# Modulated transformer layers with causal grouped-query attention and routed feed-forward experts

A Trainium2 kernel in raw Bass, and a series of changes to it. Each change is traced through the code, then its result is given.

The kernel normalises and modulates the input per batch, runs causal attention with 32 query heads over 8 key/value heads, and then steps through the segments of feed-forward and head chunks listed in `SEGMENTS`. Each engine has its own instruction stream in one block, and every hand-over between engines is an explicit semaphore wait on a count. In `attend`, each batch has 16 units of four heads: PE writes scores into banks 0 to 3, DVE subtracts the row maximum, PE transposes, ACT takes the exponential into `probsT`, and PE multiplies by `v1`, whose last column of ones gives the row sum. Banks 6 and 7 hold the weighted sums that DVE's `normalise` divides, while banks 4 and 5 carry the next batch's projections and the transposed heads. Weights stream through two-slot buffers such as `wmod` and `w_in`, and many matrix products use high and low parts to keep precision.

## The inputs

The reference program's inputs, by name, type and shape:

~~~text
L0_attn_x: float32 [4, 256, 512]
L0_attn_wq: float32 [512, 512]
L0_attn_wk: float32 [512, 128]
L0_attn_wv: float32 [512, 128]
L0_attn_wo: float32 [512, 512]
L0_ffn_gate_w: float32 [16, 512]
L0_ffn_w_gate_up: float32 [16, 256, 512]
L0_ffn_w_down: float32 [16, 512, 128]
L0_ffn_shared_w_gate_up: float32 [1024, 512]
L0_ffn_shared_w_down: float32 [512, 512]
L0_c: float32 [4, 512]
L0_wmod: float32 [512, 3072]
L1_attn_Wq: float32 [4096, 512]
L1_attn_bq: float32 [4096]
L1_attn_Wk: float32 [1024, 512]
L1_attn_bk: float32 [1024]
L1_attn_Wv: float32 [1024, 512]
L1_attn_bv: float32 [1024]
L1_attn_Wo: float32 [512, 4096]
L1_attn_M: float32 [8, 128, 128]
L1_attn_z: float32 [8, 128]
L1_ffn_gate_w: float32 [1376, 512]
L1_ffn_up_w: float32 [1376, 512]
L1_ffn_down_w: float32 [512, 1376]
L1_ffn_gate_scale: float32 []
L1_ffn_up_scale: float32 []
L1_ffn_down_scale: float32 []
L1_c: float32 [4, 512]
L1_wmod: float32 [512, 3072]
~~~

## The kernel

This version passes the check below. Parts that the changes do not touch are left out, as marked.

~~~python
from contextlib import ExitStack
import numpy as np
import concourse.bass as bass
from concourse import mybir
FP = mybir.dt.float32
FR = mybir.dt.float32r
BF = mybir.dt.bfloat16
U32 = mybir.dt.uint32
ALU = mybir.AluOpType
ACT = mybir.ActivationFunctionType
AX = mybir.AxisListType
P = 128
D = 512
KC = D // P
B, S = 4, 256
T = B * S
HALF = T // 2
TH = HALF // P
NH, NKV, HD = 32, 8, 16
REP = NH // NKV
VW = HD + 1
QKV = NH * HD + 2 * NKV * HD
STACK = 4 * HD
PAIRS = NH // 2
E = 16
SHARED = 4
H1 = 8
G1 = 4
FF = 1376
FFN_W = KC * 2 * P + D
UP_W = KC * 2 * P
MZ = KC * P
MZ_W = P + 2
HEAD_W = KC * P + MZ_W + G1 * D
EPS = 1e-5
DEN_EPS = 1e-6
NEG = -1e30
MOD_CH = 6
MOD_BANK = (0, 1, 2, 3, 6, 7, 4, 5, 6, 0, 1, 2)
FFN0, HEADS, FFN1 = range(3)
N_STEPS = {FFN0: SHARED + E, HEADS: H1, FFN1: (FF + P - 1) // P}
SEGMENTS = []
# ... lines 43 to 48 left out
LAST_STEP = _at - 1
UNITS = 2 * NKV
TURN_Q1 = 1
TURN_XN = 3
PROJECT = (5, 7)
TURN_Q0 = 9
def steps(eng, base, n, body):
    pairs = (n - 3) // 2
    body(base, 0, 0)
    body(base + 1, 0, 1)
    with eng.Fori(0, pairs) as i:
        body(base + 2, i, None)
        body(base + 3, i, None)
    for s in range(2 + 2 * pairs, n):
        body(base + s, 0, s)
def build(nc, d):
    ctx = ExitStack()
    with ctx:
        def sem(name):
            return ctx.enter_context(nc.semaphore(name))
        def sb(name, shape, dt=FP, where=ctx):
            return where.enter_context(nc.sbuf_tensor(name, shape, dt))
# ... lines 71 to 120 left out
        q_stack = sb("q_stack", [P, 2, PAIRS, P], FR, early)
        k_stack = sb("k_stack", [P, NKV // 2, S], FR, early)
        shifted = sb("shifted", [P, 2, REP, S], FP, early)
        probsT = sb("probsT", [P, 2, 2, REP * P], FP, early)
        early.close()
        w_in = sb("w_in", [P, 2, HEAD_W])
# ... lines 127 to 138 left out
        rden = sb("rden", [P, 2, 2])
        logits = sb("logits", [P, TH, E])
        top8 = sb("top8", [P, TH, 8])
        top_at = sb("top_at", [P, TH, 8], U32)
        top_f = sb("top_f", [P, TH, 2])
        gap = sb("gap", [P, TH])
        e2 = sb("e2", [P, TH])
        w1 = sb("w1", [P, TH])
        w2 = sb("w2", [P, TH])
        pick1 = sb("pick1", [P, TH, E])
        pick2 = sb("pick2", [P, TH, E])
        combT = sb("combT", [E, HALF])
        gate1b = sb("gate1b", [P, B, D])
        gates = sb("gates", [P, 2, B, D])
        heads_out = xn[:, 2:4, :]
        ps = ctx.enter_context(nc.psum_tensor("ps", [P, 8, 512], FP))
        x_in = [sem(f"x_in{h}") for h in range(2)]
        small_in = sem("small_in")
        late_in = sem("late_in")
        wqkv_arrived = sem("wqkv_arrived")
        wo_arrived = sem("wo_arrived")
        wmod_in = [sem(f"wmod_in{r}") for r in range(2)]
        w_arrived = [sem(f"w_arrived{r}") for r in range(2)]
        ones_stored = sem("ones_stored")
        comb_stored = sem("comb_stored")
        share_in = [sem(f"share_in{r}") for r in range(2)]
        out_stored = sem("out_stored")
        const_zero = sem("const_zero")
        const_ready = sem("const_ready")
        const_bf = sem("const_bf")
        ones_ready = sem("ones_ready")
        silu_c_done = sem("silu_c_done")
        mod_mm = sem("mod_mm")
        row_ev = sem("row_ev")
        mod_turned = sem("mod_turned")
# ... lines 174 to 189 left out
        wqkv_lo_done = sem("wqkv_lo_done")
        qkv_mm = sem("qkv_mm")
        qkv_hi_done = sem("qkv_hi_done")
        qkv_lo_done = sem("qkv_lo_done")
        q_turned = sem("q_turned")
        q_ev = sem("q_ev")
        k_turned = sem("k_turned")
        k_ev = sem("k_ev")
        v_ev = sem("v_ev")
        scored = sem("scored")
        max_done = sem("max_done")
        shift_done = sem("shift_done")
        probs_turned = sem("probs_turned")
        exp_done = sem("exp_done")
        pv_done = sem("pv_done")
        rsum_done = sem("rsum_done")
        heads_ev = sem("heads_ev")
        heads_turned = sem("heads_turned")
        heads_hi = sem("heads_hi")
        heads_taken = sem("heads_taken")
        proj_done = sem("proj_done")
        addend_done = sem("addend_done")
        resid_done = sem("resid_done")
        logits_mm = sem("logits_mm")
        router = sem("router")
        gap_done = sem("gap_done")
        e2_done = sem("e2_done")
        comb_done = sem("comb_done")
        comb_turned = sem("comb_turned")
        comb_ev = sem("comb_ev")
        group_pair = sem("group_pair")
        group_sum = sem("group_sum")
        up_hi = sem("up_hi")
        up_lo = sem("up_lo")
        down_hi = sem("down_hi")
        down_lo = sem("down_lo")
        up_done = sem("up_done")
        down_done = sem("down_done")
        silu_done = sem("silu_done")
        scaled_done = sem("scaled_done")
# ... lines 230 to 244 left out
        def cols_count(l, q):
            return 4 * l + (0, 1, None, 2, 3)[q]
        def mod_used(at):
            l, q = at // MOD_CH, at % MOD_CH
            return (gate_row_done, 2 * l + (1 if q == 2 else 2)) if q in (2, 5) else \
                (mod_turned, cols_count(l, q) + 1)
        def half_tiles(half):
            return range(half * TH, (half + 1) * TH)
        def kind_of(a):
            return next(k for k, _, base, n in SEGMENTS if base <= a < base + n)
        def ffn_count(a):
            return a if a < HEAD0 else a - 2 * H1
        def chunk_of(a, i):
            kind, _, base, _ = next(s for s in SEGMENTS if s[2] <= a < s[2] + s[3])
            return kind, a - base + 2 * i
        @block.sync
        def _(sp):
            for l in range(2):
                sp.dma_start(cond[:, l], d["cond"][l]).then_inc(small_in, 16)
            for j in range(2):
                sp.dma_start(wmod[:, j], d["wmod"][0, j]).then_inc(wmod_in[j], 16)
            for h in range(2):
                sp.dma_start(x[:, h * TH:(h + 1) * TH], d["x"][:, h * TH:(h + 1) * TH]).then_inc(x_in[h], 16)
            sp.dma_start(wqkv_in[:], d["wqkv"]).then_inc(wqkv_arrived, 16)
            sp.dma_start(wo_in[:], d["wo"]).then_inc(wo_arrived, 16)
            sp.dma_start(gw[:], d["gate_w"]).then_inc(late_in, 16)
            sp.dma_start(bq[:], d["bq"]).then_inc(late_in, 16)
            sp.dma_start(scales[:], d["scales"].to_broadcast([P, 3])).then_inc(late_in, 16)
            sp.wait_ge(ones_ready, 1)
            sp.dma_start(d["comb"][0:SHARED, :].rearrange("s (r t) -> s r t", t=P),
                         ones_row[:].unsqueeze(1).to_broadcast([SHARED, T // P, P])).then_inc(ones_stored, 16)
            for j in range(2, 2 * MOD_CH):
                sp.wait_ge(mod_mm, j - 1)
                sp.dma_start(wmod[:, j % 2], d["wmod"][j // MOD_CH, j % MOD_CH]).then_inc(wmod_in[j % 2], 16)
            def load(a, i, s):
                if a == 0:
                    sp.wait_ge(proj_done, 2)
                if a >= 2:
                    sp.wait_ge(down_lo, a - 1 + 2 * i)
                kind, c = chunk_of(a, i)
                width = HEAD_W if kind == HEADS else FFN_W
                sp.dma_start(w_in[:, a % 2, 0:width], d["chunks"][kind][c]).then_inc(w_arrived[a % 2], 16)
            for _, _, base, n in SEGMENTS:
                steps(sp, base, n, load)
            for h in range(2):
                sp.wait_ge(resid_done, 7 + h)
                sp.dma_start(d["out"][:, h * TH:(h + 1) * TH], x[:, h * TH:(h + 1) * TH]).then_inc(out_stored, 16)
            sp.wait_ge(out_stored, 32)
        @block.gpsimd
        def _(pool):
            g = nc.gpsimd
            g.memset(ident[:], 0.0).then_inc(const_zero, 1)
            g.memset(causal[:], 0.0).then_inc(const_zero, 1)
            g.memset(minus_half[:], -0.5).then_inc(const_zero, 1)
# ... lines 299 to 301 left out
            g.iota(iota_e[:], pattern=[[1, E]], base=0, channel_multiplier=0,
                   allow_small_or_imprecise_dtypes=True).then_inc(const_zero, 1)
            pool.wait_ge(const_zero, 6)
            g.affine_select(out=ident[:], in_=ident[:], compare_op=ALU.not_equal, fill=1.0,
                            base=0, pattern=[[-1, P]], channel_multiplier=1).then_inc(const_ready, 1)
            g.affine_select(out=causal[:], in_=causal[:], compare_op=ALU.is_ge, fill=NEG,
# ... lines 308 to 310 left out
            def ln_root(n):
                h = slice(n * TH, (n + 1) * TH)
                var, root = (mv0[:, h, 1], rstd0[:, h]) if n < 2 else (mv[:, :, 1], rstd[:])
                pool.wait_ge(ln_stats, n + 1)
                g.tensor_scalar(var_eps[:], var, EPS, 1.0, ALU.add, ALU.mult).then_inc(ln_eps, 1)
                pool.wait_ge(ln_eps, n + 1)
                g.tensor_tensor(root, var_eps[:], minus_half[:], ALU.pow).then_inc(ln_rstd, 1)
            def rest_of_batch(c):
                pool.wait_ge(act_hi_done, c + 1)
                g.tensor_tensor(xa_lo[:], h32[:, 0], xa_hi[:].bitcast(FP), ALU.subtract).then_inc(act_lo_done, 1)
            def rest_of_act(m):
                b = m % B
                pool.wait_ge(act_hi_done, m + 1)
                cols = slice(b * S, (b + 1) * S)
                g.tensor_tensor(act_lo[:, :, cols], h32[:, m % 2], act_hi[:, :, cols].bitcast(FP),
                                ALU.subtract).then_inc(act_lo_done, 1)
# ... lines 327 to 358 left out
                def body(a, i, s):
                    if a < LAST_STEP:
                        rest_of_weights(a + 1, i)
                    if s in (0, 1) and seg < 5:
                        rest_of_act(6 + 2 * seg + s)
# ... lines 364 to 367 left out
        def _(act):
            a_ = nc.scalar
            act.wait_ge(small_in, 2 * 16)
            a_.activation(silu_c[:], cond[:], ACT.Silu).then_inc(silu_c_done, 1)
            def take_row(at):
                act.wait_ge(mod_mm, at + 1)
                if at >= 2:
                    done, count = mod_used(at - 2)
                    act.wait_ge(done, count)
                a_.activation(mod_row[:, at % 2], ps[0:B, MOD_BANK[at], :], ACT.Copy).then_inc(row_ev, 1)
            def split_act(m):
                b = m % B
                act.wait_ge(h32_done, m + 1)
                a_.activation(act_hi[:, :, b * S:(b + 1) * S], h32[:, m % 2], ACT.Copy).then_inc(act_hi_done, 1)
            def split_batch(c):
                act.wait_ge(h32_done, c + 1)
                a_.activation(xa_hi[:], h32[:, 0], ACT.Copy).then_inc(act_hi_done, 1)
            def split_qkv(c, j):
                act.wait_ge(qkv_mm, 2 * c + (j + 1))
                a_.activation(q_parts[:, j, :, 0::2, :], ps[:, 4, :].rearrange("p (h e) -> p h e", e=HD)
                              .unsqueeze(2).to_broadcast([P, NH, 2, HD]), ACT.Copy)
                k = ps[:, 5, 0:P].rearrange("p (g e) -> p g e", e=HD)
                a_.activation(k_parts[:, j, :, 0:2, :], k.unsqueeze(2).to_broadcast([P, NKV, 2, HD]),
                              ACT.Copy).then_inc(qkv_hi_done, 1)
            def take_q(c, iblk):
                act.wait_ge(q_turned, 4 * c + (2 * iblk + 1))
                a_.activation(q_stack[:, iblk, 0:PAIRS // 2, :], ps[:, 4:6, :], ACT.Copy).then_inc(q_ev, 1)
            def take_k(c):
                act.wait_ge(k_turned, c + 1)
                a_.activation(k_stack[:, 0:2, :].rearrange("p g t -> p (g t)"), ps[:, 4, :], ACT.Copy).then_inc(k_ev, 1)
            take_row(0)
            take_row(1)
            act.wait_ge(wqkv_arrived, 16)
            a_.activation(wqkv_hi[:], wqkv_in[:], ACT.Copy).then_inc(wqkv_hi_done, 1)
            split_batch(0)
            act.wait_ge(wo_arrived, 16)
            a_.activation(wo_hi[:], wo_in[:], ACT.Copy).then_inc(wqkv_hi_done, 1)
            split_qkv(0, 0)
            split_qkv(0, 1)
            act.wait_ge(const_ready, 1)
            act.wait_ge(wqkv_lo_done, 2)
            take_q(0, 0)
            take_k(0)
            for at in range(2, MOD_CH):
                take_row(at)
            act.wait_ge(late_in, 3 * 16)
            a_.activation(gw_hi[:], gw[:], ACT.Copy).then_inc(gw_split, 1)
            def attend(b, more):
                for n in range(UNITS):
                    nj = n // NKV + 1
                    act.wait_ge(probs_turned, UNITS * b + (n + 1))
                    if n >= 2:
                        act.wait_ge(pv_done, UNITS * b + (n - 1))
                    a_.activation(probsT[:, n % 2, 0:nj, :], ps[:, 2 * (n % 2):2 * (n % 2) + nj, :], ACT.Exp,
                                  scale=float(HD) ** -0.5).then_inc(exp_done, 1)
                    if n + 1 == TURN_Q1:
                        take_q(b, 1)
                    if more and n + 1 == TURN_XN:
                        split_batch(b + 1)
                    for j in range(2):
                        if more and n + 1 == PROJECT[j]:
                            split_qkv(b + 1, j)
                    if more and n + 1 == TURN_Q0:
                        take_q(b + 1, 0)
                    if more and n + 1 == UNITS - 1:
                        take_k(b + 1)
                act.wait_ge(heads_turned, b + 1)
                a_.activation(act_hi[:, :, b * S:(b + 1) * S] if isinstance(b, int) else act_hi[:, :, bass.ts(b, S)],
                              ps[:, 4:6, :].rearrange("p c (m s) -> p (c m) s", s=S),
                              ACT.Copy).then_inc(heads_hi, 1)
            with act.Fori(0, B - 1) as b:
                attend(b, True)
            attend(B - 1, False)
            def gate_rows(c):
                dst = gate1b[:] if c == 3 else gates[:, c % 2]
                act.wait_ge(gate_mm, c + 1)
                if c == 2:
                    act.wait_ge(resid_done, 2)
                a_.activation(dst, ps[:, 0:4, :], ACT.Copy).then_inc(gate_ev, 1)
            gate_rows(0)
            for at in range(MOD_CH, MOD_CH + 3):
                take_row(at)
# ... lines 450 to 456 left out
            def split_up(a, i):
                kind, r = kind_of(a), a % 2
                used = MZ + MZ_W if kind == HEADS else UP_W
                act.wait_ge(w_arrived[r], 16 * (a // 2 + 1) + 16 * i)
                if a >= 2:
                    act.wait_ge(up_done, a - 1 + 2 * i)
                a_.activation(w_hi[:, r, 0:used], w_in[:, r, 0:used], ACT.Copy).then_inc(up_hi, 1)
            def split_down(a, i):
                kind, r = kind_of(a), a % 2
                at = MZ + MZ_W if kind == HEADS else UP_W
                if kind == HEADS:
                    act.wait_ge(group_sum, a - HEAD0 + 1 + 2 * i)
                if a >= 2:
                    act.wait_ge(down_done, a - 1 + 2 * i)
                a_.activation(w_hi[:, r, UP_W:UP_W + D], w_in[:, r, at:at + D], ACT.Copy).then_inc(down_hi, 1)
            def split_inner(a, i):
                if a >= 2:
                    act.wait_ge(down_done, a - 1 + 2 * i)
                a_.activation(inner_hi[:, a % 2], inner[:, a % 2], ACT.Copy).then_inc(inner_hi_done, 1)
            def route(h):
                act.wait_ge(gap_done, h + 1)
                a_.activation(e2[:], gap[:], ACT.Exp).then_inc(e2_done, 1)
                act.wait_ge(comb_turned, h + 1)
                if h == 1:
                    act.wait_ge(comb_stored, 16)
                a_.activation(combT[:], ps[0:E, 3, :], ACT.Copy).then_inc(comb_ev, 1)
                act.wait_ge(comb_ev, h + 1)
                act.dma_start(d["comb"][SHARED:SHARED + E, h * HALF:(h + 1) * HALF], combT[:]).then_inc(comb_stored, 16)
                act.wait_ge(comb_stored, 16 * (h + 1))
            def ffn_step(a, i, half, layer0):
                r = a % 2
                if layer0:
# ... lines 489 to 491 left out
                    act.dma_start(share[:, r], d["comb"][bass.ds(c, 1), half * HALF:(half + 1) * HALF]
                                  .to_broadcast([P, HALF])).then_inc(share_in[r], 16)
                k = ffn_count(a)
                act.wait_ge(up_done, a + 1 + 2 * i)
                if k >= 2:
                    act.wait_ge(inner_done, k - 1 + 2 * i)
                gate_scale = one[:, 0:1] if layer0 else scales[:, 0:1]
                a_.activation(silu[:, r], ps[:, 2 * r, :], ACT.Silu, scale=gate_scale).then_inc(silu_done, 1)
                act.wait_ge(inner_done, k + 1 + 2 * i)
                split_inner(a, i)
            def head_step(a, i, s):
                r, k = a % 2, a - HEAD0
                if s != 0:
                    act.wait_ge(ret_turned, retrieved_before(a) + 2 * i)
                    act.wait_ge(down_done, a - 2 + 2 * i)
                    a_.activation(inner_hi[:, 1 - r], ps[:, 2 * (1 - r), :], ACT.Copy).then_inc(inner_hi_done, 1)
                act.wait_ge(below_done, k + 1 + 2 * i)
                if k >= 1:
                    act.wait_ge(sig_done, k + 2 * i)
                a_.activation(silu[:, 0], below[:], ACT.Exp).then_inc(elu_done, 1)
                act.wait_ge(sig_done, k + 1 + 2 * i)
                if k >= 1:
                    act.wait_ge(up_done, a + 2 * i)
                a_.activation(sig_hi[:], sig[:], ACT.Copy).then_inc(sig_hi_done, 1)
            def retrieved_before(a):
                return a - HEAD0
            def last_retrieved(a):
                act.wait_ge(ret_turned, a - HEAD0 + 1)
                act.wait_ge(down_done, a - 1)
                a_.activation(inner_hi[:, a % 2], ps[:, 2 * (a % 2), :], ACT.Copy).then_inc(inner_hi_done, 1)
            split_up(0, 0)
            split_down(0, 0)
# ... lines 524 to 527 left out
                def body(a, i, s):
                    if a < LAST_STEP:
                        split_up(a + 1, i)
                    if kind == HEADS:
                        head_step(a, i, s)
                    else:
                        ffn_step(a, i, half, kind == FFN0)
                    if a < LAST_STEP:
                        split_down(a + 1, i)
                    if s in (0, 1) and seg < 5:
                        split_act(6 + 2 * seg + s)
# ... lines 539 to 542 left out
        def _(dve):
            v = nc.vector
            links = [0]
            def link(ins):
                links[0] += 1
                ins.then_inc(router, 1)
                dve.wait_ge(router, links[0])
            dve.wait_ge(const_ready, 3)
            v.tensor_copy(ident_r[:], ident[:])
            v.tensor_copy(ident_bf[:], ident[:])
            v.tensor_copy(causal_bf[:], causal[:]).then_inc(const_bf, 1)
            def mod_columns(l, q):
                dve.wait_ge(mod_turned, cols_count(l, q) + 1)
                v.tensor_scalar(modc[:, l, q * KC:(q + 1) * KC, :],
                                ps[:, MOD_BANK[MOD_CH * l + q], 0:KC * B].rearrange("p (m b) -> p m b", b=B),
                                1.0 if q in (1, 4) else 0.0, None, ALU.add).then_inc(mod_cols, 1)
            def make_gate(l, w):
                at = MOD_CH * l + (2, 5)[w]
                dve.wait_ge(row_ev, at + 1)
                if l == 1:
                    dve.wait_ge(gate_mm, w + 1)
                row = mod_row[:, at % 2]
                link(v.tensor_scalar(sign[:], row, 0.0, 2.0, ALU.is_ge, ALU.mult))
                gate = gate_row[:, w]
                link(v.scalar_tensor_tensor(gate, sign[:], -1.0, row, ALU.add, ALU.mult))
                link(v.tensor_scalar(gate, gate, 0.25, None, ALU.max))
                v.scalar_tensor_tensor(gate, sign[:], -1.0, gate, ALU.add, ALU.mult).then_inc(gate_row_done, 1)
                dve.wait_ge(gate_row_done, 2 * l + w + 1)
            def norm(n):
                tiles = half_tiles(n % 2)
                if n < 2:
                    dve.wait_ge(x_in[n % 2], 16)
                for j, t in enumerate(tiles):
                    v.bn_stats(stats[:, j, :], x[:, t, :]).then_inc(ln_tmp, 1)
# ... lines 577 to 588 left out
            def norm_batch(c):
                for j in range(2):
                    t = bass.ds(2 * c + j, 1)
                    ins = v.tensor_scalar(xn[:, j:j + 1, :], x[:, t, :], mv0[:, t, 0], rstd0[:, t],
                                          ALU.subtract, ALU.mult)
                ins.then_inc(xn0_done, 1)
            def modulate_batch(c):
                dve.wait_ge(turned, c + 1)
                dve.wait_ge(act_lo_done, c)
                for k in range(KC):
                    src = ps[:, 4 + k // 2, (k % 2) * S:(k % 2 + 1) * S]
                    ins = v.tensor_scalar(h32[:, 0, k, :], src, modc[:, 0, KC + k, bass.ds(c, 1)],
                                          modc[:, 0, k, bass.ds(c, 1)], ALU.mult, ALU.add)
                ins.then_inc(h32_done, 1)
            def rest_of_qkv(c, j):
                dve.wait_ge(qkv_hi_done, 2 * c + (j + 1))
                q = ps[:, 4, :].rearrange("p (h e) -> p h e", e=HD)
                v.tensor_tensor(q_parts[:, j, :, 1::2, :], q.unsqueeze(2).to_broadcast([P, NH, 2, HD]),
                                q_parts[:, j, :, 0::2, :].bitcast(FP), ALU.subtract)
                k = ps[:, 5, 0:P].rearrange("p (g e) -> p g e", e=HD)
                v.tensor_tensor(k_parts[:, j, :, 2:4, :], k.unsqueeze(2).to_broadcast([P, NKV, 2, HD]),
                                k_parts[:, j, :, 0:2, :].bitcast(FP), ALU.subtract)
                v.tensor_copy(v_next[:, j], ps[:, 5, P:2 * P].rearrange("p (g e) -> p g e", e=HD)).then_inc(qkv_lo_done, 1)
            def take_q(c, iblk):
                dve.wait_ge(q_turned, 4 * c + (2 * iblk + 2))
                v.tensor_copy(q_stack[:, iblk, PAIRS // 2:PAIRS, :].rearrange("p a t -> p (a t)"),
                              ps[:, 4:6, :].rearrange("p c n -> p (c n)")).then_inc(q_ev, 1)
            def take_k(c):
                dve.wait_ge(k_turned, c + 1)
                v.tensor_copy(k_stack[:, 2:4, :].rearrange("p g t -> p (g t)"), ps[:, 5, :]).then_inc(k_ev, 1)
            def take_v(c):
                dve.wait_ge(qkv_lo_done, 2 * c + 2)
                v.tensor_copy(v1[:, :, :, 0:HD], v_next[:]).then_inc(v_ev, 1)
            def modulate(m, banks):
                ln, b = m // B, m % B
                l, q = ln // 2, 3 * (ln % 2)
                dve.wait_ge(turned, m + 1)
                if m >= 2:
                    dve.wait_ge(act_lo_done, m - 1)
                for k in range(KC):
                    src = ps[:, banks + k // 2, (k % 2) * S:(k % 2 + 1) * S]
                    ins = v.tensor_scalar(h32[:, m % 2, k, :], src, modc[:, l, (q + 1) * KC + k, b:b + 1],
                                          modc[:, l, q * KC + k, b:b + 1], ALU.mult, ALU.add)
                ins.then_inc(h32_done, 1)
            def residual(seq, gate, down_scale, bank):
                for j, t in enumerate(half_tiles(seq % 2)):
                    ins = v.scalar_tensor_tensor(xn[:, j, :], ps[:, bank + j, :], down_scale,
                                                 gate[:, t // 2, :], ALU.mult, ALU.mult)
                ins.then_inc(addend_done, 1)
                dve.wait_ge(addend_done, seq + 1)
                tiles = half_tiles(seq % 2)
                v.tensor_tensor(x[:, tiles[0]:tiles[0] + TH, :], x[:, tiles[0]:tiles[0] + TH, :], xn[:],
                                ALU.add).then_inc(resid_done, 1)
                dve.wait_ge(resid_done, seq + 1)
# ... lines 643 to 655 left out
            rest_of_qkv(0, 1)
            v.memset(v1[:, :, :, HD:VW], 1.0).then_inc(heads_taken, 1)
            take_v(0)
            dve.wait_ge(wqkv_lo_done, 2)
            take_q(0, 0)
            take_k(0)
            make_gate(0, 0)
            mod_columns(0, 3)
            mod_columns(0, 4)
            make_gate(0, 1)
            dve.wait_ge(gw_split, 1)
            v.tensor_tensor(gw_lo[:], gw[:], gw_hi[:].bitcast(FP), ALU.subtract).then_inc(gw_split, 1)
            dve.wait_ge(ln_rstd, 2)
            def attend(b, more):
                def normalise(q):
                    iblk, bank = q // 2, 6 + q % 2
                    dve.wait_ge(pv_done, UNITS * b + (4 * q + 4))
                    o = ps[:, bank, 0:16 * VW].rearrange("p (h e) -> p h e", e=VW)
                    v.reciprocal(rsum[:, q % 2, :], o[:, :, HD]).then_inc(rsum_done, 1)
                    dve.wait_ge(rsum_done, 4 * b + (q + 1))
                    dst = heads_out[:, iblk, (q % 2) * 256:(q % 2 + 1) * 256].rearrange("p (h e) -> p h e", e=HD)
                    v.tensor_tensor(dst, o[:, :, 0:HD], rsum[:, q % 2, :].unsqueeze(2).to_broadcast([P, 16, HD]),
                                    ALU.mult).then_inc(heads_ev, 1)
                for n in range(UNITS):
                    iblk, r = n // NKV, n % 2
                    w = P * (iblk + 1)
                    sc = ps[:, 2 * r:2 * r + 2, 0:2 * w].rearrange("p c (h s) -> p c h s", h=2)
                    dve.wait_ge(scored, UNITS * b + (n + 1))
                    v.tensor_reduce(row_max[:, r, :].rearrange("p (c h) -> p c h", c=2), sc, AX.X, ALU.max).then_inc(max_done, 1)
                    dve.wait_ge(max_done, UNITS * b + (n + 1))
                    if n >= 2:
                        dve.wait_ge(probs_turned, UNITS * b + (n - 1))
                    v.tensor_tensor(shifted[:, r, :, 0:w].rearrange("p (c h) s -> p c h s", c=2), sc,
                                    row_max[:, r, :].rearrange("p (c h) -> p c h", c=2).unsqueeze(3)
                                    .to_broadcast([P, 2, 2, w]), ALU.subtract).then_inc(shift_done, 1)
                    if n >= 6 and (n - 6) % 4 == 0:
                        normalise((n - 6) // 4)
                    if more and n == 0:
                        norm_batch(b + 1)
                    if n == TURN_Q1 + 1:
                        take_q(b, 1)
                    if more and n == TURN_XN:
                        modulate_batch(b + 1)
                    for j in range(2):
                        if more and n == PROJECT[j]:
                            rest_of_qkv(b + 1, j)
                    if more and n == TURN_Q0 + 1:
                        take_q(b + 1, 0)
                if more:
                    take_k(b + 1)
                normalise(3)
                if more:
                    take_v(b + 1)
                dve.wait_ge(heads_hi, b + 1)
                lo = act_lo[:, :, b * S:(b + 1) * S] if isinstance(b, int) else act_lo[:, :, bass.ts(b, S)]
                hi = act_hi[:, :, b * S:(b + 1) * S] if isinstance(b, int) else act_hi[:, :, bass.ts(b, S)]
                v.tensor_tensor(lo, ps[:, 4:6, :].rearrange("p c (m s) -> p (c m) s", s=S),
                                hi.bitcast(FP), ALU.subtract).then_inc(heads_taken, 1)
# ... lines 714 to 748 left out
            def rest_of_inner(a, i):
                dve.wait_ge(inner_hi_done, a + 1 + 2 * i)
                if a >= 2:
                    dve.wait_ge(down_done, a - 1 + 2 * i)
# ... lines 753 to 767 left out
            def rest_of_retrieved(a, i):
                rest_of_inner(a, i)
                v.tensor_tensor(inner_lo[:, a % 2], ps[:, 2 * (a % 2), :], inner_hi[:, a % 2].bitcast(FP),
                                ALU.subtract).then_inc(inner_lo_done, 1)
# ... lines 772 to 803 left out
                def body(a, i, s):
                    if kind == HEADS:
                        head_step(a, i, s)
                    else:
                        ffn_step(a, i, kind == FFN0)
                    if s in (0, 1) and seg < 5:
                        modulate(6 + 2 * seg + s, 2 * ((a + 1) % 2))
# ... lines 811 to 819 left out
        def _(pe):
            t_ = nc.tensor
            def three(out, w, xs, first, last):
                t_.matmul(out, w[0], xs[0], start=first, stop=False)
                t_.matmul(out, w[0], xs[1], start=False, stop=False)
                return t_.matmul(out, w[1], xs[0], start=False, stop=last)
            def modulation(at):
                pe.wait_ge(wmod_in[at % 2], 16 * (at // 2 + 1))
                for k in range(KC):
                    ins = t_.matmul(ps[0:B, MOD_BANK[at], :], silu_c[:, at // MOD_CH, k, :], wmod[:, at % 2, k, :],
                                    start=k == 0, stop=k == KC - 1)
                ins.then_inc(mod_mm, 1)
            def turn_row(at):
                pe.wait_ge(row_ev, at + 1)
                for m in range(KC):
                    c = m * B
                    ins = t_.transpose(ps[:, MOD_BANK[at], c:c + B], mod_row[:, at % 2, m * P:(m + 1) * P],
                                       ident[0:B, 0:B])
                ins.then_inc(mod_turned, 1)
            def gate_rows(c):
                pe.wait_ge(gate_row_done, c + 1)
                if c >= 1:
                    pe.wait_ge(gate_ev, c)
                for b in range(B):
                    ins = t_.matmul(ps[:, b, :], row_of[:, b, :], gate_row[:, c % 2, :], start=True, stop=True)
                ins.then_inc(gate_mm, 1)
            def turn(m, bank):
                for k in range(KC):
                    for j in range(2):
                        c = (k % 2) * S + j * P
                        ins = t_.transpose(ps[:, bank + k // 2, c:c + P],
                                           xn[:, 2 * (m % 2) + j, k * P:(k + 1) * P], ident[:])
                ins.then_inc(turned, 1)
            def turn_batch(c):
                pe.wait_ge(xn0_done, c + 1)
                for k in range(KC):
                    for j in range(2):
                        at = (k % 2) * S + j * P
                        ins = t_.transpose(ps[:, 4 + k // 2, at:at + P], xn[:, j, k * P:(k + 1) * P], ident[:])
                ins.then_inc(turned, 1)
            def project(c, j):
# ... lines 861 to 870 left out
                ins.then_inc(qkv_mm, 1)
            def stack_q(c, iblk, part):
                if part == 0 and iblk == 0:
                    pe.wait_ge(qkv_lo_done, 2 * c + 2)
                elif part == 0:
                    pe.wait_ge(heads_taken, c + 1)
                    pe.wait_ge(k_ev, 2 * c + 2)
                else:
                    pe.wait_ge(q_ev, 4 * c + (2 * iblk + 1))
                for a in range(PAIRS // 2):
                    h = 2 * (part * PAIRS // 2 + a)
# ... lines 882 to 885 left out
            def stack_k(c):
                pe.wait_ge(q_ev, 4 * c + 2)
                for a in range(NKV // 2):
                    for j in range(2):
                        both = k_parts[:, j, 2 * a:2 * a + 2, :, :].rearrange("p g a e -> p (g a e)")
                        at = (a % 2) * S + j * P
                        ins = t_.matmul(ps[:, 4 + a // 2, at:at + P], both, ident_r[:], start=True, stop=True)
                ins.then_inc(k_turned, 1)
            pe.wait_ge(silu_c_done, 1)
# ... lines 895 to 912 left out
            turn_row(4)
            pe.wait_ge(mod_cols, 4)
            pe.wait_ge(row_ev, 6)
            def attend(b, more):
                pe.wait_ge(k_ev, 2 * b + 2)
                pe.wait_ge(q_ev, 4 * b + 2)
                def score(n):
                    iblk, gr, r = n // NKV, n % NKV, n % 2
                    w = P * (iblk + 1)
                    if n >= 2:
                        pe.wait_ge(exp_done, UNITS * b + (n - 1))
                    if n == NKV:
                        pe.wait_ge(q_ev, 4 * b + 4)
                    rows = slice(STACK * (gr % 2), STACK * (gr % 2 + 1))
                    for h in range(REP):
                        at = (h % 2) * w
                        t_.matmul(ps[:, 2 * r + h // 2, at:at + w],
                                  q_stack[rows, iblk, gr // 2 * REP + h, :], k_stack[rows, gr // 2, 0:w],
                                  start=True, stop=True)
                        ins = t_.matmul(ps[:, 2 * r + h // 2, at + w - P:at + w], ident_bf[:], causal_bf[:],
                                        start=False, stop=True, skip_group_check=True)
                    ins.then_inc(scored, 1)
                def turn_scores(n):
                    r = n % 2
                    pe.wait_ge(shift_done, UNITS * b + (n + 1))
                    for j in range(n // NKV + 1):
                        for h in range(REP):
                            ins = t_.transpose(ps[:, 2 * r + j, h * P:(h + 1) * P],
                                               shifted[:, r, h, j * P:(j + 1) * P], ident[:])
                    ins.then_inc(probs_turned, 1)
                def weigh(n):
                    iblk, gr, r = n // NKV, n % NKV, n % 2
                    pe.wait_ge(exp_done, UNITS * b + (n + 1))
                    if n == 0:
                        pe.wait_ge(v_ev, b + 1)
                    if n >= NKV and gr % 4 == 0:
                        pe.wait_ge(heads_ev, 4 * b + (n // 4 - 1))
                    for h in range(REP):
                        c = ((gr % 4) * REP + h) * VW
                        for j in range(iblk + 1):
                            ins = t_.matmul(ps[:, 6 + gr // 4, c:c + VW], probsT[:, r, j, h * P:(h + 1) * P],
                                            v1[:, j, gr, :], start=j == 0, stop=j == iblk)
                    ins.then_inc(pv_done, 1)
                def meanwhile(n):
                    for part in range(2):
                        if n == TURN_Q1 + part:
                            stack_q(b, 1, part)
                        if more and n == TURN_Q0 + part:
                            stack_q(b + 1, 0, part)
                        if more and n == PROJECT[part]:
                            project(b + 1, part)
                    if more and n == TURN_XN:
                        pe.wait_ge(q_ev, 4 * b + 4)
                        turn_batch(b + 1)
                score(0)
                score(1)
                turn_scores(0)
                meanwhile(1)
                for n in range(2, UNITS):
                    score(n)
                    turn_scores(n - 1)
                    weigh(n - 2)
                    if n < UNITS - 1:
                        meanwhile(n)
                if more:
                    stack_k(b + 1)
                turn_scores(UNITS - 1)
                weigh(UNITS - 2)
                weigh(UNITS - 1)
                pe.wait_ge(heads_ev, 4 * b + 4)
                if more:
                    pe.wait_ge(k_ev, 2 * b + 4)
                for iblk in range(2):
                    for k in range(KC):
                        c = (k % 2) * S + iblk * P
                        ins = t_.transpose(ps[:, 4 + k // 2, c:c + P], heads_out[:, iblk, k * P:(k + 1) * P], ident[:])
                ins.then_inc(heads_turned, 1)
            with pe.Fori(0, B - 1) as b:
                attend(b, True)
            attend(B - 1, False)
            gate_rows(0)
            pe.wait_ge(heads_taken, B + 1)
            pe.wait_ge(wqkv_lo_done, 2)
            for half in range(2):
                if half == 1:
                    pe.wait_ge(gate_ev, 1)
                for j in range(TH):
                    t = half * TH + j
                    for k in range(KC):
                        ins = three(ps[:, 4 * (1 - half) + j, :],
                                    (act_hi[:, k, t * P:(t + 1) * P], act_lo[:, k, t * P:(t + 1) * P]),
                                    (wo_hi[:, k, :], wo_lo[:, k, :]), k == 0, k == KC - 1)
# ... lines 1005 to 1046 left out
            def down(a, i, s, seg):
                r = a % 2
                pe.wait_ge(down_lo, a + 1 + 2 * i)
                pe.wait_ge(inner_lo_done, a + 1 + 2 * i)
                if s == 0:
                    pe.wait_ge(resid_done, seg + 2)
                last = s is not None and s == SEGMENTS[seg][3] - 1
                for j in range(TH):
                    ins = three(ps[:, 4 + j, :], (inner_hi[:, r, j * P:(j + 1) * P], inner_lo[:, r, j * P:(j + 1) * P]),
                                (w_hi[:, r, UP_W:UP_W + D], w_lo[:, r, UP_W:UP_W + D]), s == 0, last)
                ins.then_inc(down_done, 1)
            def xs_of(half):
                cols = slice(half * HALF, (half + 1) * HALF)
                return lambda k: (act_hi[:, k, cols], act_lo[:, k, cols])
# ... lines 1061 to 1073 left out
            def inner_done_of(a):
                return ret_done if kind_of(a) == HEADS else inner_done
            def inner_count(a):
                if kind_of(a) == HEADS:
                    return a - HEAD0
                return ffn_count(a)
            def turn_retrieved(a, i):
                r, k = a % 2, a - HEAD0
                pe.wait_ge(ret_done, k + 1 + 2 * i)
                for j in range(TH):
                    ins = t_.transpose(ps[:, 2 * r, j * P:(j + 1) * P], inner[:, r, j * P:(j + 1) * P], ident[:])
                ins.then_inc(ret_turned, 1)
# ... lines 1086 to 1127 left out
def _chunks(w_gate, w_up, w_down):
    gu = np.stack([w_gate, w_up])
    gu = gu.reshape(2, P, KC, P).transpose(3, 2, 0, 1).reshape(P, UP_W)
    return np.concatenate([gu, w_down.T], axis=1)
def _by_k(w):
    return np.ascontiguousarray(w.reshape(KC, P, -1).transpose(1, 0, 2))
def kernel(**inputs):
# ... lines 1135 to 1170 left out
    d = {k[3:]: nc.dram_tensor(k, a.shape, FP, kind="ExternalInput").ap() for k, a in arrays.items()}
    d["chunks"] = {FFN0: d["ffn0"], HEADS: d["heads"], FFN1: d["ffn1"]}
    d["comb"] = nc.dram_tensor("comb", [SHARED + E, T], FP, kind="Internal").ap()
    d["out"] = nc.dram_tensor("out", [P, T // P, D], FP, kind="ExternalOutput").ap()
# ... lines 1175 to 1178 left out
~~~

## The check

Each version is built for the chip and then run in the instruction-level simulator with its race detector on. The run must end, and the outputs must be finite and agree with the reference within bounds. A version can fail by a data race (a PSUM bank conflict among them), a semaphore race, a deadlock, NaN or inf, wrong values, a read of memory that it has not written, or a refusal by the build. The simulator fills memory that was never written with NaN and refuses most reads of bytes that still belong to an earlier tile.

## Change 1, to the kernel above

~~~diff
--- before.py
+++ after.py
@@ -925,11 +925,12 @@
                         pe.wait_ge(q_ev, 4 * b + 4)
                     rows = slice(STACK * (gr % 2), STACK * (gr % 2 + 1))
                     for h in range(REP):
-                        at = (h % 2) * w
-                        t_.matmul(ps[:, 2 * r + h // 2, at:at + w],
+                        t_.matmul(ps[:, 2 * r + h // 2, (h % 2) * w:(h % 2 + 1) * w],
                                   q_stack[rows, iblk, gr // 2 * REP + h, :], k_stack[rows, gr // 2, 0:w],
-                                  start=True, stop=True)
-                        ins = t_.matmul(ps[:, 2 * r + h // 2, at + w - P:at + w], ident_bf[:], causal_bf[:],
+                                  start=h % 2 == 0, stop=True, skip_group_check=True)
+                    for c in range(2):
+                        ins = t_.matmul(ps[:, 2 * r + c, 0:2 * w].rearrange("p (h s) -> p h s", h=2)[:, :, w - P:w],
+                                        ident_bf[:], causal_bf[:].unsqueeze(1).to_broadcast([P, 2, P]),
                                         start=False, stop=True, skip_group_check=True)
                     ins.then_inc(scored, 1)
                 def turn_scores(n):
~~~

The change sets `start` only on the first head's score matmul in each bank and adds `causal_bf` to both heads of a bank with one strided matmul. Two things are to be checked: whether the second head's matmul, without `start`, overwrites its columns instead of adding to old data, and whether the mask matmul adds once to the last `P` columns of each head.

The score output is `ps[:, 2 * r + h // 2, ...]`, so heads 0 and 1 share one bank and heads 2 and 3 the next; `start=h % 2 == 0` is true for heads 0 and 2. The Trainium skill's page "PSUM — Partial Sum Buffer" says that a starting matmul clears the written-bits of its whole bank over the quadrants it writes, here all four, and that a matmul without the flag overwrites where a bit is clear. Head 0 sets bits only in columns `0:w`. Head 1 therefore finds columns `w:2w` clear, replaces the old data there and sets their bits.

The mask output splits `0:2 * w` into two heads and takes `w - P:w` of each. With `w` = 128 that is columns 0:128 and 128:256; with `w` = 256 it is 128:256 and 384:512, inside the 512-column bank. The broadcast supplies `causal_bf` once per head. Matmuls complete in program order, so both heads' bits are set and each named column gets one addition. The last mask matmul raises `scored` once per unit.

Verdict: it passes the check.

Result: the version passed the check.

## Change 2, on top of change 1

~~~diff
--- before.py
+++ after.py
@@ -151,6 +151,7 @@
         gate1b = sb("gate1b", [P, B, D])
         gates = sb("gates", [P, 2, B, D])
         heads_out = xn[:, 2:4, :]
+        sums = h32[0:VW, 1].rearrange("v k s -> v (k s)").rearrange("v (r q) -> v r q", r=2)
         ps = ctx.enter_context(nc.psum_tensor("ps", [P, 8, 512], FP))
         x_in = [sem(f"x_in{h}") for h in range(2)]
         small_in = sem("small_in")
@@ -202,6 +203,8 @@
         probs_turned = sem("probs_turned")
         exp_done = sem("exp_done")
         pv_done = sem("pv_done")
+        sums_ev = sem("sums_ev")
+        sums_turned = sem("sums_turned")
         rsum_done = sem("rsum_done")
         heads_ev = sem("heads_ev")
         heads_turned = sem("heads_turned")
@@ -413,6 +416,11 @@
             act.wait_ge(late_in, 3 * 16)
             a_.activation(gw_hi[:], gw[:], ACT.Copy).then_inc(gw_split, 1)
             def attend(b, more):
+                def take_sums(n):
+                    act.wait_ge(pv_done, UNITS * b + (n + 1))
+                    if n >= 2:
+                        act.wait_ge(sums_turned, UNITS * b + (n - 1))
+                    a_.activation(sums[:, n % 2], ps[0:VW, 6, :], ACT.Copy).then_inc(sums_ev, 1)
                 for n in range(UNITS):
                     nj = n // NKV + 1
                     act.wait_ge(probs_turned, UNITS * b + (n + 1))
@@ -431,6 +439,9 @@
                         take_q(b + 1, 0)
                     if more and n + 1 == UNITS - 1:
                         take_k(b + 1)
+                    if n >= 1:
+                        take_sums(n - 1)
+                take_sums(UNITS - 1)
                 act.wait_ge(heads_turned, b + 1)
                 a_.activation(act_hi[:, :, b * S:(b + 1) * S] if isinstance(b, int) else act_hi[:, :, bass.ts(b, S)],
                               ps[:, 4:6, :].rearrange("p c (m s) -> p (c m) s", s=S),
@@ -946,14 +957,18 @@
                     pe.wait_ge(exp_done, UNITS * b + (n + 1))
                     if n == 0:
                         pe.wait_ge(v_ev, b + 1)
-                    if n >= NKV and gr % 4 == 0:
-                        pe.wait_ge(heads_ev, 4 * b + (n // 4 - 1))
+                    else:
+                        pe.wait_ge(sums_ev, UNITS * b + n)
+                    if n % 4 == 1 and n > 4:
+                        pe.wait_ge(heads_ev, 4 * b + n // 4)
+                    for j in range(iblk + 1):
+                        ins = t_.matmul(ps[0:VW, 6, :], v1[:, j, gr, :], probsT[:, r, j, :], start=j == 0, stop=j == iblk)
+                    ins.then_inc(pv_done, 1)
+                def turn_sums(n):
                     for h in range(REP):
-                        c = ((gr % 4) * REP + h) * VW
-                        for j in range(iblk + 1):
-                            ins = t_.matmul(ps[:, 6 + gr // 4, c:c + VW], probsT[:, r, j, h * P:(h + 1) * P],
-                                            v1[:, j, gr, :], start=j == 0, stop=j == iblk)
-                    ins.then_inc(pv_done, 1)
+                        c = (n % 4 * REP + h) * VW
+                        ins = t_.transpose(ps[:, 7, c:c + VW], sums[:, n % 2, h * P:(h + 1) * P], ident[0:VW, 0:VW])
+                    ins.then_inc(sums_turned, 1)
                 def meanwhile(n):
                     for part in range(2):
                         if n == TURN_Q1 + part:
@@ -973,20 +988,29 @@
                     score(n)
                     turn_scores(n - 1)
                     weigh(n - 2)
+                    if n >= 3:
+                        turn_sums(n - 3)
                     if n < UNITS - 1:
                         meanwhile(n)
                 if more:
                     stack_k(b + 1)
                 turn_scores(UNITS - 1)
                 weigh(UNITS - 2)
+                turn_sums(UNITS - 3)
                 weigh(UNITS - 1)
-                pe.wait_ge(heads_ev, 4 * b + 4)
-                if more:
-                    pe.wait_ge(k_ev, 2 * b + 4)
-                for iblk in range(2):
+                turn_sums(UNITS - 2)
+                def turn_heads(iblk):
                     for k in range(KC):
                         c = (k % 2) * S + iblk * P
                         ins = t_.transpose(ps[:, 4 + k // 2, c:c + P], heads_out[:, iblk, k * P:(k + 1) * P], ident[:])
+                    return ins
+                if more:
+                    pe.wait_ge(k_ev, 2 * b + 4)
+                pe.wait_ge(sums_ev, UNITS * b + UNITS)
+                turn_heads(0)
+                turn_sums(UNITS - 1)
+                pe.wait_ge(heads_ev, 4 * b + 4)
+                ins = turn_heads(1)
                 ins.then_inc(heads_turned, 1)
             with pe.Fori(0, B - 1) as b:
                 attend(b, True)
~~~

The change makes `weigh` produce transposed head sums in bank 6, which `take_sums` copies to `sums` and `turn_sums` transposes into bank 7. Two things are to be checked: whether the rows of `h32` under `sums` are free throughout `attend`, and whether `normalise` reads each group of heads from the bank that holds it, after the semaphore that marks it complete.

`sums` takes rows 0 to 16 of `h32` slot 1, 1024 columns as two slots of 512. During `attend`, `modulate_batch` writes `h32[:, 0]`, and `split_batch` and `rest_of_batch` read `h32[:, 0]`. From `n` = 2 on, `take_sums(n)` waits for `sums_turned` at `UNITS * b + (n - 1)`, so `turn_sums(n - 2)` has left its slot; units 0 and 1 of a later batch follow ACT's `heads_turned` wait. This place holds.

`normalise` is unchanged: `bank = 6 + q % 2`, after `pv_done` reaches `UNITS * b + (4 * q + 4)`. For `q` = 0 that count means `weigh(3)` has finished, and DVE then reads bank 6 on all 128 partitions. PE goes on to `weigh(4)`, which writes `ps[0:VW, 6, :]` after `exp_done` and ACT's `sums_ev`. Its `heads_ev` wait stands under `n % 4 == 1 and n > 4`, first true at unit 5. No wait orders `weigh(4)` against DVE's reciprocal, and both touch bank 6, partitions 0-31, which the Trainium skill's PSUM page calls a collision.

Bank 6 also now holds 17 transposed rows instead of the layout `normalise` expects. The unordered access comes first, at the first `normalise`.

Verdict: it fails with a data race.

Result: the version failed with a data race.

~~~text
PsumBankConflict: PSUM bank conflict (core 0): DVE READ(ps) and the earlier PE WRITE(ps) both use PSUM bank 6, partitions 0-31, and nothing orders them: the earlier instruction is PE instruction #251 and engine DVE is only synchronized with PE instructions through #246. Two engines may not access one 2048-byte PSUM bank within the same 32-partition quadrant at the same time, reads included and whether or not their bytes overlap (here partitions 0-16 on PE and 0-127 on DVE): the bank is one single-ported RAM per partition and the hardware does not arbitrate. On trn2 the NEFF runs to completion and NRT reports TRAINIUM_NC_ERROR_TYPE_PSUM_COLLISION (NRT_EXEC_COMPLETED_WITH_ERR, code 1004), a colliding read can return corrupted data and a colliding Activation or DVE write is mostly dropped; measured for every pairing of a PE write, an Activation read or write and a DVE read or write in one block, clean across quadrants and across banks. Order the two with a semaphore wait, or put them on different banks. (neuron-cc's scheduler fences such pairs, in a pass concourse does not run; Tile serializes the accesses to each PSUM bank.)
[cut]
~~~

## Change 3, on top of change 1

~~~diff
--- before.py
+++ after.py
@@ -151,6 +151,7 @@
         gate1b = sb("gate1b", [P, B, D])
         gates = sb("gates", [P, 2, B, D])
         heads_out = xn[:, 2:4, :]
+        sums = h32[0:VW, 1].rearrange("v k s -> v (k s)").rearrange("v (r q) -> v r q", r=2)
         ps = ctx.enter_context(nc.psum_tensor("ps", [P, 8, 512], FP))
         x_in = [sem(f"x_in{h}") for h in range(2)]
         small_in = sem("small_in")
@@ -202,6 +203,8 @@
         probs_turned = sem("probs_turned")
         exp_done = sem("exp_done")
         pv_done = sem("pv_done")
+        sums_ev = sem("sums_ev")
+        sums_turned = sem("sums_turned")
         rsum_done = sem("rsum_done")
         heads_ev = sem("heads_ev")
         heads_turned = sem("heads_turned")
@@ -413,6 +416,11 @@
             act.wait_ge(late_in, 3 * 16)
             a_.activation(gw_hi[:], gw[:], ACT.Copy).then_inc(gw_split, 1)
             def attend(b, more):
+                def take_sums(n):
+                    act.wait_ge(pv_done, UNITS * b + (n + 1))
+                    if n >= 2:
+                        act.wait_ge(sums_turned, UNITS * b + (n - 1))
+                    a_.activation(sums[:, n % 2], ps[0:VW, 6, :], ACT.Copy).then_inc(sums_ev, 1)
                 for n in range(UNITS):
                     nj = n // NKV + 1
                     act.wait_ge(probs_turned, UNITS * b + (n + 1))
@@ -431,6 +439,9 @@
                         take_q(b + 1, 0)
                     if more and n + 1 == UNITS - 1:
                         take_k(b + 1)
+                    if n >= 1:
+                        take_sums(n - 1)
+                take_sums(UNITS - 1)
                 act.wait_ge(heads_turned, b + 1)
                 a_.activation(act_hi[:, :, b * S:(b + 1) * S] if isinstance(b, int) else act_hi[:, :, bass.ts(b, S)],
                               ps[:, 4:6, :].rearrange("p c (m s) -> p (c m) s", s=S),
@@ -668,9 +679,9 @@
             dve.wait_ge(ln_rstd, 2)
             def attend(b, more):
                 def normalise(q):
-                    iblk, bank = q // 2, 6 + q % 2
-                    dve.wait_ge(pv_done, UNITS * b + (4 * q + 4))
-                    o = ps[:, bank, 0:16 * VW].rearrange("p (h e) -> p h e", e=VW)
+                    iblk = q // 2
+                    dve.wait_ge(sums_turned, UNITS * b + (4 * q + 4))
+                    o = ps[:, 7, 0:16 * VW].rearrange("p (h e) -> p h e", e=VW)
                     v.reciprocal(rsum[:, q % 2, :], o[:, :, HD]).then_inc(rsum_done, 1)
                     dve.wait_ge(rsum_done, 4 * b + (q + 1))
                     dst = heads_out[:, iblk, (q % 2) * 256:(q % 2 + 1) * 256].rearrange("p (h e) -> p h e", e=HD)
@@ -946,14 +957,18 @@
                     pe.wait_ge(exp_done, UNITS * b + (n + 1))
                     if n == 0:
                         pe.wait_ge(v_ev, b + 1)
-                    if n >= NKV and gr % 4 == 0:
-                        pe.wait_ge(heads_ev, 4 * b + (n // 4 - 1))
+                    else:
+                        pe.wait_ge(sums_ev, UNITS * b + n)
+                    if n % 4 == 1 and n > 4:
+                        pe.wait_ge(heads_ev, 4 * b + n // 4)
+                    for j in range(iblk + 1):
+                        ins = t_.matmul(ps[0:VW, 6, :], v1[:, j, gr, :], probsT[:, r, j, :], start=j == 0, stop=j == iblk)
+                    ins.then_inc(pv_done, 1)
+                def turn_sums(n):
                     for h in range(REP):
-                        c = ((gr % 4) * REP + h) * VW
-                        for j in range(iblk + 1):
-                            ins = t_.matmul(ps[:, 6 + gr // 4, c:c + VW], probsT[:, r, j, h * P:(h + 1) * P],
-                                            v1[:, j, gr, :], start=j == 0, stop=j == iblk)
-                    ins.then_inc(pv_done, 1)
+                        c = (n % 4 * REP + h) * VW
+                        ins = t_.transpose(ps[:, 7, c:c + VW], sums[:, n % 2, h * P:(h + 1) * P], ident[0:VW, 0:VW])
+                    ins.then_inc(sums_turned, 1)
                 def meanwhile(n):
                     for part in range(2):
                         if n == TURN_Q1 + part:
@@ -973,20 +988,29 @@
                     score(n)
                     turn_scores(n - 1)
                     weigh(n - 2)
+                    if n >= 3:
+                        turn_sums(n - 3)
                     if n < UNITS - 1:
                         meanwhile(n)
                 if more:
                     stack_k(b + 1)
                 turn_scores(UNITS - 1)
                 weigh(UNITS - 2)
+                turn_sums(UNITS - 3)
                 weigh(UNITS - 1)
-                pe.wait_ge(heads_ev, 4 * b + 4)
-                if more:
-                    pe.wait_ge(k_ev, 2 * b + 4)
-                for iblk in range(2):
+                turn_sums(UNITS - 2)
+                def turn_heads(iblk):
                     for k in range(KC):
                         c = (k % 2) * S + iblk * P
                         ins = t_.transpose(ps[:, 4 + k // 2, c:c + P], heads_out[:, iblk, k * P:(k + 1) * P], ident[:])
+                    return ins
+                if more:
+                    pe.wait_ge(k_ev, 2 * b + 4)
+                pe.wait_ge(sums_ev, UNITS * b + UNITS)
+                turn_heads(0)
+                turn_sums(UNITS - 1)
+                pe.wait_ge(heads_ev, 4 * b + 4)
+                ins = turn_heads(1)
                 ins.then_inc(heads_turned, 1)
             with pe.Fori(0, B - 1) as b:
                 attend(b, True)
~~~

The change makes `weigh` produce transposed sums in bank 6, copies them to `sums`, transposes them into bank 7, and has `normalise` read there after `sums_turned`. Two things are to be checked: whether `turn_sums` overwrites bank 7 only after `normalise` has finished with the previous group, and whether `h32[0:VW, 1]` has no other user while `sums` is live.

`turn_sums(n)` writes bank 7 from column `(n % 4 * REP + h) * VW`, so four units fill 272 columns and unit 4 reuses unit 0's. `normalise(q)` waits for `sums_turned` at `UNITS * b + (4 * q + 4)` and finishes by raising `heads_ev` to `4 * b + q + 1`. `weigh(5)`, `weigh(9)` and `weigh(13)` wait for `heads_ev` at `4 * b` plus 1, 2 and 3, and PE issues `turn_sums(4)`, `turn_sums(8)` and `turn_sums(12)` right after them. Before the next batch, PE waits for `4 * b + 4`. Every group is read before it is replaced. In bank 6, `take_sums(n)` waits for the `pv_done` count of `weigh(n)`, `weigh(n + 1)` waits for the `sums_ev` count of `take_sums(n)`, and PE waits for `sums_ev` at `UNITS * b + UNITS` before the next batch.

Within `attend`, `modulate_batch`, `split_batch` and `rest_of_batch` use `h32[:, 0]`. In slot 1, `take_sums(n)` waits from `n` = 2 on until `turn_sums(n - 2)` is counted, units 0 and 1 of a later batch follow ACT's `heads_turned` wait, and each `turn_sums(n)` follows a `sums_ev` wait of at least `UNITS * b + n + 1`. DVE leaves `attend` after `heads_hi`, which ACT raises after `heads_turned`, which PE raises after `turn_sums(15)`. The later `modulate` calls on DVE, which write `h32[:, m % 2]`, therefore follow the last read of `sums`.

Verdict: it passes the check.

Result: the version passed the check.

## Change 4, on top of change 1

~~~diff
--- before.py
+++ after.py
@@ -927,9 +927,9 @@
                     for h in range(REP):
                         t_.matmul(ps[:, 2 * r + h // 2, (h % 2) * w:(h % 2 + 1) * w],
                                   q_stack[rows, iblk, gr // 2 * REP + h, :], k_stack[rows, gr // 2, 0:w],
-                                  start=h % 2 == 0, stop=True, skip_group_check=True)
-                    for c in range(2):
-                        ins = t_.matmul(ps[:, 2 * r + c, 0:2 * w].rearrange("p (h s) -> p h s", h=2)[:, :, w - P:w],
+                                  start=True, stop=True)
+                    for pr in range(2):
+                        ins = t_.matmul(ps[:, 2 * r + pr, 0:2 * w].rearrange("p (h s) -> p h s", h=2)[:, :, w - P:w],
                                         ident_bf[:], causal_bf[:].unsqueeze(1).to_broadcast([P, 2, P]),
                                         start=False, stop=True, skip_group_check=True)
                     ins.then_inc(scored, 1)
~~~

The change gives both heads' score matmuls in a bank `start=True`, keeps the single strided mask matmul per bank after them, and renames its loop variable. Two things are to be checked: whether the strided output and broadcast `causal_bf` cover the last `P` columns of each head, and whether both heads' written-bits are still set when the mask matmul runs, so that it accumulates.

The mask output views `0:2 * w` as two heads and selects `w - P:w` of each. For `w` = 128 that is columns 0:128 and 128:256, and for `w` = 256 it is 128:256 and 384:512. `causal_bf[:].unsqueeze(1).to_broadcast([P, 2, P])` supplies 256 matching columns. Coverage holds, and the new loop name `pr` changes no index.

Both score matmuls of a bank now carry `start=True`. Head 0 writes `0:w` and sets those bits. Head 1 then clears the written-bits of the whole 2 KiB bank on all four quadrants, head 0's included, and sets only `w:2w`. Data is kept, bits are not. The mask matmul follows with `start=False`: in head 1's columns the bits are set and it adds, but in head 0's last 128 columns they are clear and it overwrites.

Heads 0 and 2 of every unit thus hold the mask, 0 or `NEG`, in place of scores plus mask. For the first query block that is the entire score row, and for the second it is the diagonal block, so half of all heads get attention weights that ignore their scores there.

Verdict: it gives wrong values.

Result: the version gave wrong values.

~~~text
output 0 (4, 256, 512): relative error 9.102e-01 (under 2e-2 is asked for); farthest at (1, 36, 404): -15.888825416564941 for 10.521698951721191
~~~
